# A change to a kernel

A Trainium2 kernel in raw Bass. Each change is traced through the code before it is run; then its result is given, and at the end why.

## The inputs

From the reference program:

~~~python
kernel_name = 'mk_recurrent_d2_jaxref_r8_5fe01c'
~~~

The reference program's inputs, by name, type and shape:

~~~text
L0_attn_x: float32 [32, 256, 128]
L0_attn_time_decay: float32 [128, 1]
L0_attn_time_first: float32 [128, 1]
L0_attn_time_mix: float32 [1, 1, 128]
L0_attn_Wk: float32 [128, 128]
L0_attn_Wv: float32 [128, 128]
L0_attn_Wr: float32 [128, 128]
L0_attn_Wo: float32 [128, 128]
L0_ffn_k0: bool [256, 512]
L0_ffn_k1: bool [512, 512]
L0_ffn_k2: bool [512, 128]
L0_ffn_s0: float32 []
L0_ffn_s1: float32 []
L0_ffn_s2: float32 []
L1_attn_W_in: float32 [128, 512]
L1_attn_conv_w: float32 [256, 1, 4]
L1_attn_conv_b: float32 [256]
L1_attn_W_x: float32 [256, 288]
L1_attn_W_dt: float32 [16, 256]
L1_attn_b_dt: float32 [256]
L1_attn_W_out: float32 [256, 128]
L1_ffn_shared_up: float32 [2, 64, 128]
L1_ffn_shared_down: float32 [2, 128, 64]
L1_ffn_routed_up: float32 [16, 64, 128]
L1_ffn_routed_down: float32 [16, 128, 64]
L1_ffn_router_w: float32 [16, 128]
~~~

## The kernel

This version passes the check below. Parts that the changes do not touch are left out, as marked.

~~~python
from contextlib import ExitStack
import math
import concourse.bass as bass
from concourse import mybir
ALU = mybir.AluOpType
ACT = mybir.ActivationFunctionType
AX = mybir.AxisListType
F32 = mybir.dt.float32
F16 = mybir.dt.float16
BF16 = mybir.dt.bfloat16
U8 = mybir.dt.uint8
P = 128
EPS = 1e-5
ARENA = 25 * 1024
WK_EPS = 1e-9
K_CAP = 60.0
SP_CAP = 30.0
XS = 2.0 ** 11
W0S = 2.0 ** -4
W1S = 2.0 ** -9
FS = 4.0 * 2.0 ** 2
ZS = 2.0 ** -21
SEM_NAMES = """
# ... lines 24 to 33 left out
def build(nc, A, out):
    B, T, C = A["L0_attn_x"].shape
    SEQ = 512 // T
    N = SEQ * T
    J = N // P
    G = B * T // N
    F = A["L0_ffn_k0"].shape[1]
    FC = F // P
    POOLED = 2
    DI = A["L1_attn_W_in"].shape[1] // 2
    IC = DI // P
    DS = A["L1_attn_W_dt"].shape[0]
    TAPS = A["L1_attn_conv_w"].shape[2]
    NR, E, _ = A["L1_ffn_routed_up"].shape
    NS = A["L1_ffn_shared_up"].shape[0]
    TOP_K = 4
    UC = (NS + NR) * E // P
    RC = NR * E // P
    assert G % 2 == 0
    GP = 3
    GV = RC - GP
    I_IN, I_UP, I_RW, I_WX, I_DT, I_CW, I_CB = range(7)
    NSC = 7
    XC_S, C_FAC, B_FAC, D_FAC = range(4)
    x_d = A["L0_attn_x"].rearrange("b t c -> (b t) c").rearrange("(g p j) c -> g p (j c)", p=P, j=J)
    out_d = out.rearrange("b t c -> (b t) c").rearrange("(g p j) c -> g p (j c)", p=P, j=J)
    with ExitStack() as ctx:
        def sb(name, shape, dt=F32):
            return ctx.enter_context(nc.sbuf_tensor(name, shape, dt))
        sem = {n: ctx.enter_context(nc.semaphore(n)) for n in SEM_NAMES}
        bank = [ctx.enter_context(nc.psum_tensor(f"bank{i}", [P, 512], F32)) for i in range(8)]
# ... lines 65 to 97 left out
        upH = sb("upH", [P, UC * P], F16)
        upL = sb("upL", [P, UC * P], F16)
        rwH = sb("rwH", [P, NR], F16)
        rwL = sb("rwL", [P, NR], F16)
        w_inH = sb("w_inH", [P, 2 * DI], F16)
        w_inL = sb("w_inL", [P, 2 * DI], F16)
# ... lines 104 to 107 left out
        xinv = sb("xinv", [P, 3])
# ... lines 109 to 123 left out
        xn = sb("xn", [P, J, P])
        xh = sb("xh", [P, N], F16)
        xl = sb("xl", [P, N], F16)
        thf = sb("thf", [P, N])
        gp = sb("gp", [P, N])
        sg = sb("sg", [P, N])
        prev = sb("prev", [P, SEQ, T])
# ... lines 131 to 135 left out
        def tile(layer, shape, dt=F32):
            size = math.prod(shape[1:]) * (2 if dt in (F16, BF16) else 4) // 4
            flat = arena[0:shape[0], used[layer]:used[layer] + size]
            used[layer] += size
            flat = flat if dt == F32 else flat.bitcast(dt)
            names = "abcd"[:len(shape) - 1]
            if len(names) == 1:
                return flat
            return flat.rearrange(f"p ({' '.join(names)}) -> p {' '.join(names)}", **dict(zip(names, shape[1:])))
# ... lines 145 to 180 left out
        cr = tile(1, [P, IC, N])
        bx = tile(1, [P, IC, N])
        H = tile(1, [P, IC, N])
        yb = tile(1, [P, IC, N])
# ... lines 185 to 211 left out
        WQ_ALL, WA_ALL, WK_ALL, WB_ALL = (16 * len(w) for w in (loads_q, loads_a, loads_k, loads_b))
# ... lines 213 to 218 left out
        UB, NB = len(up_b), len(up_b) + len(dn_b)
        assert len(up_b[-1]) == 2 and len(dn_b[-1]) == 1
        b_T, b_K, b_V, b_RX, b_Z0, b_Z1, b_S, b_F = bank
        q_T, q_Q, _, _, _, _, q_S, q_F = bank
        q_D = (bank[2], bank[3])
        q_U = (bank[4], bank[5])
        b_Z = ((b_K, b_V, b_Z0, b_Z1), (b_Z0, b_Z1, b_Z0, b_Z1))
        block = ctx.enter_context(nc.Block())
        def after(eng, semaphore, value):
            if not (isinstance(value, int) and value <= 0):
                eng.wait_ge(semaphore, value)
        def has(n):
            return not isinstance(n, int) or 0 <= n < G
        def at_most(n):
            return min(n, G) if isinstance(n, int) else n
        def bodies(eng, body, between={}):
            def peeled(n):
                body(n)
                if n in between:
                    between[n]()
            for n in range(3):
                peeled(n)
            with eng.Fori(3, G - 1) as n:
                body(n)
            for n in range(G - 1, G + 2):
                peeled(n)
        def paired(eng, body):
            for n in range(3):
                body(n, n % 2)
            with eng.Fori(0, (G - 4) // 2) as i:
                body(2 * i + 3, 1)
                body(2 * i + 4, 0)
            for n in range(G - 1, G + 2):
                body(n, n % 2)
        TAP_ORDER = ((0, 0), (0, 1), (1, 0), (0, 2), (1, 1), (1, 2))
        CONV_AT = {kt: i + 1 for i, kt in enumerate(TAP_ORDER)}
        CONV_DONE = [CONV_AT[k, TAPS - 2] for k in range(IC)]
        def xs_of(n):
            return x_all[:, bass.ds(n * N, N)]
        def seqs(ap):
            return ap.rearrange("p (s t) -> p s t", s=SEQ)
        @block.sync
        def _(sp):
            sp.dma_start(xs_of(0), x_d[0]).then_inc(sem["x_loaded"], 16)
            for dst, src in loads_q:
                sp.dma_start(dst, src).then_inc(sem["wq_loaded"], 16)
            sp.wait_ge(sem["x_loaded"], 16)
            sp.dma_start(xs_of(1), x_d[1]).then_inc(sem["x_loaded"], 16)
            sp.wait_ge(sem["rank_clear"], 2)
            for dst, src in loads_b:
                sp.dma_start(dst, src, allow_slow_non_contiguous=dst.shape[1] == IC).then_inc(sem["wb_loaded"], 16)
            with sp.Fori(2, G) as n:
                sp.wait_ge(sem["x_loaded"], n * 16)
                sp.dma_start(xs_of(n), x_d[bass.ds(n, 1)].rearrange("g p f -> (g p) f")).then_inc(sem["x_loaded"], 16)
            def store(n):
                sp.wait_ge(sem["b_out"], n + 1)
                dst = out_d[n] if isinstance(n, int) else out_d[bass.ds(n, 1)].rearrange("g p f -> (g p) f")
                sp.dma_start(dst, xs_of(n)).then_inc(sem["stored"], 16)
            for n in range(3):
                store(n)
            with sp.Fori(3, G) as n:
                store(n)
            sp.wait_ge(sem["stored"], 16 * G)
        @block.gpsimd
        def _(pool):
# ... lines 284 to 308 left out
            def normalise(n, ph):
                for step in range(3):
                    normalise_step(n, ph, step)
# ... lines 312 to 347 left out
            def spread_of_rows(n):
                pool.wait_ge(sem["b_stat"], n + 1)
                g.tensor_tensor(ve[:, :], mv[:, :, 1], epsc[:, :], ALU.add).then_inc(sem["b_vareps"], 1)
                pool.wait_ge(sem["b_vareps"], n + 1)
                g.tensor_tensor(rstd[:, :], ve[:, :], neghalf[:, :], ALU.pow).then_inc(sem["b_rstd"], 1)
            def constants():
                pool.wait_ge(sem["absmax_ready"], NSC)
                g.partition_all_reduce(amax[:, :], amax[:, :], P, bass.bass_isa.ReduceOp.max).then_inc(sem["absmax_all"], 1)
            bodies(pool, layer0, {1: constants, G - 1: lambda: spread_of_rows(0)})
            def spread_gates(n):
                wide = [P, J, NR, P // NR]
                pool.wait_ge(sem["b_gt"], n + 1)
                pool.wait_ge(sem["b_rs"], n + 1)
                after(pool, sem["b_gtT"], n)
                g.tensor_tensor(gx[:, :, :, :], gt[:, :, :].unsqueeze(3).to_broadcast(wide),
                                rs[:, :].unsqueeze(2).unsqueeze(3).to_broadcast(wide), ALU.mult).then_inc(sem["b_gx"], 1)
            def layer1(n):
                f, m = n, n - 1
                if has(m):
                    for c in range(GV, RC):
                        pool.wait_ge(sem["b_act"], UC * m + c + 2)
                        after(pool, sem["b_down"], UC * m)
                        pool.wait_ge(sem["b_gate"], m + 1)
                        g.tensor_tensor(prod[:, c, :], act[:, c + 1, :], gate[:, :], ALU.mult).then_inc(sem["b_actp"], 1)
                if has(f) and has(f + 1):
                    spread_of_rows(f + 1)
                if has(f):
                    spread_gates(f)
                if has(m):
                    for k in range(IC):
                        pool.wait_ge(sem["b_cr"], IC * m + k + 1)
                        pool.wait_ge(sem["b_scan"], IC * m + k + 1)
                        after(pool, sem["b_s"], m)
                        g.tensor_tensor(yb[:, k, :], H[:, k, :], cr[:, k, :], ALU.mult).then_inc(sem["b_y"], 1)
            bodies(pool, layer1)
        @block.scalar
        def _(actv):
# ... lines 385 to 390 left out
            actv.wait_ge(sem["chan_ready"], 1)
            a.activation(tch[:, 1:2], tch[:, 0:1], ACT.Exp, scale=-1.0).then_inc(sem["chan_ready"], 1)
            a.activation(tch[:, 2:3], chan[:, 1:2], ACT.Exp).then_inc(sem["chan_ready"], 1)
            actv.wait_ge(sem["mix_ready"], 1)
            def high(layer, n, j):
                actv.wait_ge(sem[("a_z0", "a_z1")[layer]], FC * n + j + 1)
                if layer:
                    after(actv, sem["a_f"], n)
                src = b_Z[layer][j][:, :]
                if layer and j < POOLED:
                    after(actv, sem["a_low"], POOLED * n)
                    a.activation(relu[:, j, :], src, ACT.Relu).then_inc(sem["a_relu"], 1)
                    actv.wait_ge(sem["a_relu"], POOLED * n + j + 1)
                    src = relu[:, j, :]
                a.activation(hh[:, layer, j, :], src, ACT.Relu).then_inc(sem[("a_hi0", "a_hi1")[layer]], 1)
            def layer0(n):
                f, m = n, n - 1
                if has(f):
                    actv.wait_ge(sem["a_xnT"], f + 1)
                    after(actv, sem["a_xm"], f)
                    a.activation(prev[:, :, 1:T], seqs(b_T[:, :])[:, :, 0:T - 1], ACT.Copy,
                                 scale=tch[:, 3:4]).then_inc(sem["a_prev"], 1)
                    after(actv, sem["a_z0"], FC * f)
                    a.activation(xh[:, :], b_T[:, :], ACT.Copy, scale=XS).then_inc(sem["a_xh"], 1)
# ... lines 415 to 429 left out
                if has(f):
                    actv.wait_ge(sem["a_kv"], f + 1)
                    after(actv, sem["a_wkv"], f)
                    a.activation(kvc[:, :], kv[:, :], ACT.Copy, scale=tch[:, 2:3]).then_inc(sem["a_kvc"], 1)
                    actv.wait_ge(sem["a_r"], f + 1)
                    a.activation(thr[:, :], b_RX[:, :], ACT.Tanh, scale=0.5).then_inc(sem["a_thr"], 1)
                    high(0, f, 0)
                    actv.wait_ge(sem["a_thr"], f + 1)
                    after(actv, sem["a_ysr"], f)
                    a.activation(sr[:, :], thr[:, :], ACT.Copy, scale=0.5, bias=0.5).then_inc(sem["a_sr"], 1)
                    high(0, f, 1)
                    high(0, f, 2)
                    high(0, f, 3)
                if has(m):
                    actv.wait_ge(sem["a_f"], m + 1)
                    after(actv, sem["a_gp"], m)
                    if isinstance(m, int) and m == 0:
                        actv.wait_ge(sem["const_done"], 1)
                    a.activation(thf[:, :], b_F[:, :], ACT.Tanh, scale=c3[:, 2:3]).then_inc(sem["a_thf"], 1)
            def weights():
                turned_high(0)
                actv.wait_ge(sem["scales_ready"], 1)
                for i in range(UB):
                    actv.wait_ge(sem["prep_turned"], i + 1)
                    w = min(UC * P - 4 * i * P, 4 * P)
                    last = a.activation(upH[:, 4 * i * P:4 * i * P + w], (b_K, b_V)[i % 2][:, 0:w], ACT.Copy,
                                        scale=wsc[:, I_UP:I_UP + 1])
                    if i == UB - 1:
                        last = a.activation(rwH[:, :], (b_K, b_V)[i % 2][:, w:w + NR], ACT.Copy, scale=wsc[:, I_RW:I_RW + 1])
                    last.then_inc(sem["prep_high"], 1)
            def turned_high(n):
                actv.wait_ge(sem["b_xnT"], n + 1)
                after(actv, sem["b_up"], UC * n)
                a.activation(xh[:, :], q_T[:, :], ACT.Copy, scale=XS).then_inc(sem["b_xh"], 1)
            bodies(actv, layer0, {G: weights})
            GELU_SET, EXP_SET, SILU_SET = "gelu_and_others", "natural_log_exp_and_others", "silu_and_others"
            def layer1(n, par):
                f, m, t = n, n - 1, n - 2
                def gates_out():
                    actv.wait_ge(sem["b_gtT"], m + 1)
                    after(actv, sem["b_actg"], GV * m)
                    after(actv, sem["b_actp"], GP * m)
                    a.activation(gate[:, :], q_Q[:, :], ACT.Copy).then_inc(sem["b_gate"], 1)
                def ffn_silu():
                    actv.wait_ge(sem["b_down"], UC * (t + 1))
                    after(actv, sem["b_sg"], t)
                    a.activation(gp[:, :], q_F[:, :], ACT.Silu).then_inc(sem["b_g"], 1)
                def conv_input(k):
                    actv.wait_ge(sem["b_xin"], IC * f + k + 1)
                    after(actv, sem["b_conv"], IC * f * (TAPS - 1))
                    after(actv, sem["b_xc"], IC * f)
                    a.activation(u[:, k, :], q_U[k][:, :], ACT.Identity, scale=cws[:, k, TAPS - 1:TAPS],
                                 bias=cb[:, k:k + 1]).then_inc(sem["b_u0"], 1)
                def res_silu(k):
                    actv.wait_ge(sem["b_res"], IC * f + k + 1)
                    if has(t):
                        actv.wait_ge(sem["b_cr"], IC * t + k + 1)
                    a.activation(r[:, par, k, :], (q_T, q_S)[k][:, :], ACT.Silu,
                                 scale=xinv[:, I_IN:I_IN + 1]).then_inc(sem["b_r"], 1)
                def high_z():
                    actv.wait_ge(sem["b_z"], m + 1)
                    after(actv, sem["b_b"], m)
                    a.activation(z[:, :], q_D[0][:, :], ACT.Copy, scale=ZS).then_inc(sem["b_zh"], 1)
                def step_size(k):
                    actv.wait_ge(sem["b_d"], IC * m + k + 1)
                    after(actv, sem["b_delta"], IC * m)
                    a.activation(xdt[:, k, :], q_D[1 - k][:, :], ACT.Identity, scale=fac[:, D_FAC:D_FAC + 1],
                                 bias=bdt[:, k:k + 1]).then_inc(sem["b_xdt"], 1)
                def conv_silu(k):
                    actv.wait_ge(sem["b_conv"], IC * f * (TAPS - 1) + CONV_DONE[k])
                    if has(t):
                        actv.wait_ge(sem["b_bx"], IC * t + IC)
                    a.activation(xc[:, par, k, :], u[:, k, :], ACT.Silu).then_inc(sem["b_xc"], 1)
                def exponential(k):
                    actv.wait_ge(sem["b_xdt"], IC * m + k + 1)
                    a.activation(e_[:, k, :], xdt[:, k, :], ACT.Exp).then_inc(sem["b_e"], 1)
                def logarithm(k):
                    actv.wait_ge(sem["b_em"], IC * m + k + 1)
                    a.activation(e_[:, k, :], e_[:, k, :], ACT.Ln, bias=1.0).then_inc(sem["b_ln"], 1)
                def high_xc(k):
                    actv.wait_ge(sem["b_xc"], IC * f + k + 1)
                    after(actv, sem["b_c"], IC * f)
                    a.activation(xch[:, k, :], xc[:, par, k, :], ACT.Copy, scale=fac[:, XC_S:XC_S + 1]).then_inc(sem["b_xch"], 1)
                def gelu(c):
                    actv.wait_ge(sem["b_up"], UC * f + c + 1)
                    if has(m):
                        if c > GV:
                            actv.wait_ge(sem["b_actp"], GP * m + c - GV)
                        elif c:
                            actv.wait_ge(sem["b_actg"], GV * m + c)
                        else:
                            actv.wait_ge(sem["b_down"], UC * m + 1)
                    a.activation(act[:, c, :], q_U[c % 2][:, :], ACT.Gelu, scale=xinv[:, I_UP:I_UP + 1]).then_inc(sem["b_act"], 1)
                if has(m):
                    gates_out()
                if has(t):
                    ffn_silu()
                if has(f):
                    conv_input(0)
                    conv_input(1)
                if has(m):
                    high_z()
                    step_size(0)
                if has(f):
                    res_silu(0)
# ... lines 535 to 544 left out
                if has(f):
                    actv.wait_ge(sem["b_lg"], f + 1)
                    after(actv, sem["b_gt"], f)
                    a.activation(pe_[:, :, 0:NR], lg[:, :, :], ACT.Exp, scale=xinv[:, I_RW:I_RW + 1]).then_inc(sem["b_pe"], 1)
                    high_xc(0)
                if has(m):
# ... lines 551 to 556 left out
                    high_xc(1)
                    for c in range(2, UC):
                        gelu(c)
                if has(f) and has(f + 1):
                    turned_high(f + 1)
                a.preload_act_table_set(SILU_SET)
            a.preload_act_table_set(SILU_SET)
            paired(actv, layer1)
        @block.vector
        def _(dve):
            v = nc.vector
            steps = [0]
            def link(ins):
                steps[0] += 1
                ins.then_inc(sem["chain"], 1)
                dve.wait_ge(sem["chain"], steps[0])
            def row_stats(n):
                for j in range(J):
                    last = v.bn_stats(st[:, j, :], x_all[:, bass.ds(n * N + j * P, P)])
                last.then_inc(sem["bn_done"], 1)
            def row_moments(ready):
                for j in range(J):
                    last = v.bn_aggr(mv[:, j, :], st[:, j, :])
                last.then_inc(ready, 1)
# ... lines 581 to 584 left out
            def links(*instructions):
                for ins in instructions:
                    steps[0] += 1
                    ins.then_inc(sem["chain"], 1)
                dve.wait_ge(sem["chain"], steps[0])
            dve.wait_ge(sem["wa_loaded"], WA_ALL)
            v.tensor_scalar(tch[:, 3:4], chan[:, 2:3], -1.0, 1.0, ALU.mult, ALU.add).then_inc(sem["mix_ready"], 1)
# ... lines 592 to 608 left out
            def low(layer, n, j):
                dve.wait_ge(sem[("a_hi0", "a_hi1")[layer]], FC * n + j + 1)
                v.scalar_tensor_tensor(hl[:, layer, j, :], b_Z[layer][j][:, :], 0.0, hh[:, layer, j, :],
                                       ALU.max, ALU.subtract).then_inc(sem[("a_lo0", "a_lo1")[layer]], 1)
# ... lines 613 to 674 left out
            def magnitudes():
                flat = "p a b -> p (a b)"
                dve.wait_ge(sem["wb_loaded"], WB_ALL)
                dve.wait_ge(sem["const_ready"], 9)
                for i, w in ((I_IN, w_in[:, :]), (I_UP, up_n[:, :, :].rearrange(flat)), (I_RW, rw_n[:, :]),
                             (I_WX, wx[:, :, :].rearrange(flat)), (I_DT, wdt[:, :]),
                             (I_CW, cw[:, :, :].rearrange(flat)), (I_CB, cb[:, :])):
                    v.tensor_reduce(amax[0:w.shape[0], i:i + 1], w, AX.X, ALU.max,
                                    apply_absolute_value=True).then_inc(sem["absmax_ready"], 1)
            def col(t, i):
                return t[:, i:i + 1]
# ... lines 686 to 688 left out
                def pow2_of(dst, src):
                    return v.tensor_scalar(dst.bitcast(mybir.dt.int32), src.bitcast(mybir.dt.int32), 0x7F800000,
                                           None, ALU.bitwise_and)
# ... lines 692 to 716 left out
                def halves(high, low, src, factor):
                    link(v.tensor_scalar(high, src, factor, None, ALU.mult))
                    return v.scalar_tensor_tensor(low, src, factor, high, ALU.mult, ALU.subtract)
# ... lines 720 to 751 left out
                        last = v.scalar_tensor_tensor(rwL[:, :], ps[:, w:w + NR], col(wsc, I_RW), rwH[:, :],
                                                      ALU.mult, ALU.subtract)
                    last.then_inc(sem["prep_out"], 1)
            def turned_low(n):
                dve.wait_ge(sem["b_xh"], n + 1)
                after(dve, sem["b_up"], UC * n)
                v.scalar_tensor_tensor(xl[:, :], q_T[:, :], XS, xh[:, :], ALU.mult, ALU.subtract).then_inc(sem["b_xl"], 1)
            def normalised(n):
                dve.wait_ge(sem["b_rstd"], n + 1)
                after(dve, sem["b_xnT"], n)
                for j in range(J):
                    last = v.tensor_scalar(xn[:, j, :], x_all[:, bass.ds(n * N + j * P, P)], mv[:, j, 0:1],
                                           rstd[:, j:j + 1], ALU.subtract, ALU.mult)
                last.then_inc(sem["b_xn"], 1)
# ... lines 766 to 780 left out
            def gates(n):
                dve.wait_ge(sem["b_rep"], n + 1)
                v.tensor_tensor(gt[:, :, :], pe_[:, :, 0:NR], rep[:, :, 0:NR], ALU.subtract).then_inc(sem["b_gt"], 1)
            def conv(n, k, t):
                if t == 0:
                    dve.wait_ge(sem["b_u0"], IC * n + k + 1)
                else:
                    dve.wait_ge(sem["b_conv"], IC * n * (TAPS - 1) + CONV_AT[k, t - 1])
                back = TAPS - 1 - t
                uk = seqs(u[:, k, :])[:, :, back:]
                v.scalar_tensor_tensor(uk, seqs(q_U[k][:, :])[:, :, 0:T - back], cws[:, k, t:t + 1], uk, ALU.mult, ALU.add)\
                    .then_inc(sem["b_conv"], 1)
            def layer1(n, par):
                f, m, t = n, n - 1, n - 2
                ahead = has(f) and has(f + 1)
                def gated(c):
                    dve.wait_ge(sem["b_act"], UC * m + c + 2)
                    after(dve, sem["b_down"], UC * m)
                    dve.wait_ge(sem["b_gate"], m + 1)
                    v.tensor_tensor(prod[:, c, :], act[:, c + 1, :], gate[:, :],
                                    ALU.mult).then_inc(sem["b_actg"], 1)
                def low_z():
                    dve.wait_ge(sem["b_zh"], m + 1)
                    v.scalar_tensor_tensor(z[32:64, :], q_D[0][32:64, :], ZS, z[32:64, :], ALU.mult,
                                           ALU.subtract).then_inc(sem["b_zl"], 1)
                def cap(k):
                    dve.wait_ge(sem["b_e"], IC * m + k + 1)
                    v.tensor_scalar(e_[:, k, :], e_[:, k, :], math.exp(SP_CAP), None, ALU.min).then_inc(sem["b_em"], 1)
                def softplus(k):
                    dve.wait_ge(sem["b_ln"], IC * m + k + 1)
                    v.tensor_tensor(delta[:, k, :], xdt[:, k, :], e_[:, k, :], ALU.max).then_inc(sem["b_delta"], 1)
                def output_weight(k):
                    dve.wait_ge(sem["b_c"], IC * m + k + 1)
                    dve.wait_ge(sem["b_r"], IC * m + k + 1)
                    after(dve, sem["b_y"], IC * m)
                    v.scalar_tensor_tensor(cr[:, k, :], q_D[1 - k][:, :], fac[:, C_FAC:C_FAC + 1], r[:, 1 - par, k, :],
                                           ALU.mult, ALU.mult).then_inc(sem["b_cr"], 1)
                def low_xc(k):
                    dve.wait_ge(sem["b_xch"], IC * f + k + 1)
                    v.scalar_tensor_tensor(xcl[:, k, :], xc[:, par, k, :], fac[:, XC_S:XC_S + 1], xch[:, k, :],
                                           ALU.mult, ALU.subtract).then_inc(sem["b_xcl"], 1)
                def scan_input(k):
                    v.scalar_tensor_tensor(bx[:, k, :], q_T[:, :], fac[:, B_FAC:B_FAC + 1], xc[:, 1 - par, k, :],
                                           ALU.mult, ALU.mult).then_inc(sem["b_bx"], 1)
                def state(k):
                    dve.wait_ge(sem["b_bx"], IC * m + k + 1)
                    dve.wait_ge(sem["b_delta"], IC * m + k + 1)
                    after(dve, sem["b_y"], IC * m)
                    for s in range(SEQ):
                        w = slice(s * T, (s + 1) * T)
                        last = v.tensor_tensor_scan(H[:, k, w], delta[:, k, w], bx[:, k, w], 0.0, ALU.mult, ALU.add)
                    last.then_inc(sem["b_scan"], 1)
                if ahead:
                    if isinstance(f, int) and f == G - 2:
                        dve.wait_ge(sem["a_x1"], G)
                    row_stats(f + 1)
                if has(t):
                    dve.wait_ge(sem["b_g"], t + 1)
                    dve.wait_ge(sem["b_s"], t + 1)
                    after(dve, sem["b_sgT"], t)
                    v.tensor_tensor(sg[:, :], q_S[:, :], gp[:, :], ALU.mult).then_inc(sem["b_sg"], 1)
                if has(f):
                    lp = q_Q[:, 0:J * NR].rearrange("p (j r) -> p j r", r=NR)
                    if ahead:
                        dve.wait_ge(sem["bn_done"], G + f + 2)
# ... lines 846 to 849 left out
                if has(f):
                    dve.wait_ge(sem["b_mx"], f + 1)
                    after(dve, sem["b_pe"], f)
                    v.tensor_tensor(lg[:, :, :], lp, mx[:, :].unsqueeze(2).to_broadcast([P, J, NR]),
                                    ALU.subtract).then_inc(sem["b_lg"], 1)
                if has(m):
                    gated(0)
                if has(f):
                    for k, tap in TAP_ORDER[:3]:
                        conv(f, k, tap)
                if has(m):
                    low_z()
                if has(f):
                    for k, tap in TAP_ORDER[3:]:
                        conv(f, k, tap)
                if ahead:
                    normalised(f + 1)
                if has(m):
                    gated(1)
                    gated(2)
                    output_weight(0)
                    gated(3)
                    cap(0)
                    cap(1)
                    output_weight(1)
# ... lines 875 to 878 left out
                    dve.wait_ge(sem["b_sgT"], t + 1)
                    v.tensor_tensor(xs_of(t), xs_of(t), q_Q[:, :], ALU.add).then_inc(sem["b_out"], 1)
                if has(m):
                    gated(4)
                    dve.wait_ge(sem["b_b"], m + 1)
                    scan_input(0)
                    scan_input(1)
                    softplus(0)
                    softplus(1)
                    state(0)
                    state(1)
                if has(f):
                    low_xc(0)
                    low_xc(1)
                if ahead:
                    turned_low(f + 1)
            paired(dve, layer1)
        @block.tensor
        def _(pe):
            def mm(ps, lhsT, rhs, start=True, stop=True):
                return nc.tensor.matmul(ps, lhsT, rhs, start=start, stop=stop)
            def split3(ps, wh, wl, h, l):
                mm(ps, wh, h, True, False)
                mm(ps, wh, l, False, False)
                return mm(ps, wl, h, False, True)
            def turn_rows(ps):
                for j in range(J):
                    last = nc.tensor.transpose(ps[:, j::J], xn[:, j, :], ident[:, :])
                return last
            def turn_back(ps):
                for j in range(J):
                    last = nc.tensor.transpose(ps[:, j * P:(j + 1) * P], sg[:, j::J], ident[:, :])
                return last
# ... lines 912 to 916 left out
            def layer0(n):
                f, m, t = n, n - 1, n - 2
                def hidden0(j):
                    if j < 2:
                        pe.wait_ge(sem[("a_ek", "a_kv")[j]], f + 1)
                    elif has(m):
                        pe.wait_ge(sem["a_lo1"], (FC - POOLED) * m + j - POOLED + 1)
                    mm(b_Z[0][j][:, :], w0[:, j * P:(j + 1) * P], xh[:, :], True, False)
                    mm(b_Z[0][j][:, :], w0[:, j * P:(j + 1) * P], xl[:, :], False, True).then_inc(sem["a_z0"], 1)
                def hidden1(j):
                    if j < 2:
                        pe.wait_ge(sem["a_lo0"], FC * m + FC)
                    else:
                        pe.wait_ge(sem["a_relu"], POOLED * m + j - 1)
                    for k in range(FC):
                        w = w1[:, k, j * P:(j + 1) * P]
                        mm(b_Z[1][j][:, :], w, hh[:, 0, k, :], k == 0, False)
                        last = mm(b_Z[1][j][:, :], w, hl[:, 0, k, :], False, k == FC - 1)
                    last.then_inc(sem["a_z1"], 1)
# ... lines 936 to 979 left out
                if has(m):
                    pe.wait_ge(sem["a_y"], m + 1)
                    after(pe, sem["a_sg"], m)
                    mm(b_S[:, :], wsqT[:, 3, :], ya[:, :]).then_inc(sem["a_s"], 1)
            def weights():
                pe.wait_ge(sem["b_xn"], 1)
                turn_rows(q_T).then_inc(sem["b_xnT"], 1)
                for i, batch in enumerate(batches):
                    if i >= 2:
                        pe.wait_ge(sem["prep_out"], i - 1)
                    col = 0
                    for src, width in batch:
                        rows, cols = src.shape[0], src.shape[1]
                        last = nc.tensor.transpose((b_K, b_V)[i % 2][0:cols, col:col + rows], src, ident[0:rows, 0:rows])
                        col += rows
                    last.then_inc(sem["prep_turned"], 1)
            bodies(pe, layer0, {G: weights})
            def xc_product(ps, wh, wl, i):
                w = slice(i * P, (i + 1) * P)
                for k in range(IC):
                    mm(ps[:, :], wh[:, k, w], xch[:, k, :], k == 0, False)
                    mm(ps[:, :], wh[:, k, w], xcl[:, k, :], False, False)
                    last = mm(ps[:, :], wl[:, k, w], xch[:, k, :], False, k == IC - 1)
                return last
            def layer1(n, par):
                f, m, t = n, n - 1, n - 2
                def product_in(ps, i):
                    w = slice(i * P, (i + 1) * P)
                    return split3(ps[:, :], w_inH[:, w], w_inL[:, w], xh[:, :], xl[:, :])
                def conv_in(i):
                    if has(m):
                        pe.wait_ge(sem["b_act"], UC * m + UC - 1 + i)
                    product_in(q_U[i], i).then_inc(sem["b_xin"], 1)
                def residual_in(i):
                    if i == 0:
                        after(pe, sem["b_bx"], IC * m)
                    elif has(t):
                        pe.wait_ge(sem["b_sg"], t + 1)
                    product_in((q_T, q_S)[i], IC + i).then_inc(sem["b_res"], 1)
                def low_rank():
                    after(pe, sem["b_cr"], IC * m)
                    for k in range(IC):
                        mm(q_D[0][:, :], s1W[:, k, :], xch[:, k, :], k == 0, False)
                        last = mm(q_D[0][:, :], s1W[:, k, :], xcl[:, k, :], False, k == IC - 1)
                    last.then_inc(sem["b_z"], 1)
                def steps(i):
                    pe.wait_ge(sem["b_zl"], m + 1)
                    mm(q_D[1 - i][:, :], s2W[:, i * P:(i + 1) * P], z[:, :]).then_inc(sem["b_d"], 1)
                def output_weights(i):
                    pe.wait_ge(sem["b_xdt"], IC * m + i + 1)
                    xc_product(q_D[1 - i], wcH, wcL, i).then_inc(sem["b_c"], 1)
                def expert_in(c):
                    if c >= 2:
                        pe.wait_ge(sem["b_act"], UC * f + c - 1)
                    else:
                        pe.wait_ge(sem["b_conv"], IC * f * (TAPS - 1) + CONV_DONE[c])
                    w = slice(c * P, (c + 1) * P)
                    split3(q_U[c % 2][:, :], upH[:, w], upL[:, w], xh[:, :], xl[:, :]).then_inc(sem["b_up"], 1)
                def expert_out(c):
                    if c > GV:
                        pe.wait_ge(sem["b_actp"], GP * m + c - GV)
                    elif c:
                        pe.wait_ge(sem["b_actg"], GV * m + c)
                    else:
                        pe.wait_ge(sem["b_act"], UC * m + 1)
                        after(pe, sem["b_g"], m)
                    h = prod[:, c - 1, :] if c else act[:, 0, :]
                    mm(q_F[:, :], dnT[:, c * P:(c + 1) * P], h, c == 0, c == UC - 1).then_inc(sem["b_down"], 1)
                def gates_turned():
                    pe.wait_ge(sem["b_gx"], f + 1)
                    pe.wait_ge(sem["b_lg"], f + 1)
                    if has(t):
                        pe.wait_ge(sem["b_out"], t + 1)
                    for j in range(J):
                        last = nc.tensor.transpose(q_Q[:, j::J], gx[:, j, :, :].rearrange("p r i -> p (r i)"), ident[:, :])
                    last.then_inc(sem["b_gtT"], 1)
                if has(f):
                    pe.wait_ge(sem["b_xl"], f + 1)
                    conv_in(0)
                    conv_in(1)
                    after(pe, sem["b_gate"], f)
                    for j in range(J):
                        ps = q_Q[:, j * NR:(j + 1) * NR]
                        mm(ps, xh[:, j::J], rwH[:, :], True, False)
                        mm(ps, xl[:, j::J], rwH[:, :], False, False)
                        last = mm(ps, xh[:, j::J], rwL[:, :], False, True)
                    last.then_inc(sem["b_rout"], 1)
                if has(m):
                    pe.wait_ge(sem["b_xcl"], IC * m + IC)
                    low_rank()
                if has(f):
                    residual_in(0)
                    residual_in(1)
                if has(t):
                    pe.wait_ge(sem["b_sg"], t + 1)
                    if has(f):
# ... lines 1076 to 1080 left out
                    turn_back(q_Q).then_inc(sem["b_sgT"], 1)
                if has(m):
                    expert_out(0)
                    steps(0)
                    steps(1)
                    expert_out(1)
                    output_weights(0)
                    output_weights(1)
                    if has(f):
                        pe.wait_ge(sem["b_r"], IC * f + 1)
                    else:
                        pe.wait_ge(sem["b_bx"], IC * m)
                    mm(q_T[:, :], s2B[:, :], z[:, :]).then_inc(sem["b_b"], 1)
                    expert_out(2)
                    expert_out(3)
# ... lines 1096 to 1099 left out
                for c in range(2, UC):
# ... lines 1101 to 1103 left out
                        expert_out(c)
                    if has(f) and c == 5:
                        gates_turned()
                    if has(f) and has(f + 1) and c == 6:
                        pe.wait_ge(sem["b_xn"], f + 2)
                        if has(m):
                            pe.wait_ge(sem["b_bx"], IC * m + IC)
                        else:
                            pe.wait_ge(sem["b_r"], IC * f + 1)
                        turn_rows(q_T).then_inc(sem["b_xnT"], 1)
                if has(m):
                    pe.wait_ge(sem["b_y"], IC * m + IC)
                    if has(f):
                        pe.wait_ge(sem["b_r"], IC * f + IC)
                    for k in range(IC):
                        last = mm(q_S[:, :], w_out[:, k, :], yb[:, k, :], k == 0, k == IC - 1)
                    last.then_inc(sem["b_s"], 1)
            pe.wait_ge(sem["a_x1"], G)
            pe.wait_ge(sem["prep_out"], NB)
            pe.wait_ge(sem["prep_sbuf"], 1)
            paired(pe, layer1)
_INS = ["L0_attn_x", "L0_attn_time_decay", "L0_attn_time_first", "L0_attn_time_mix", "L0_attn_Wk", "L0_attn_Wv",
# ... lines 1126 to 1129 left out
def kernel(**inputs):
# ... lines 1131 to 1136 left out
    for name in _INS:
# ... lines 1138 to 1141 left out
        args[name] = nc.dram_tensor(f"in_{name}", a.shape, _mybir.dt.from_np(a.dtype), kind="ExternalInput").ap()
    out = nc.dram_tensor("out_0", inputs["L0_attn_x"].shape, F32, kind="ExternalOutput").ap()
# ... lines 1144 to 1147 left out
~~~

## The check

Each version is built for the chip and then run in the instruction-level simulator with its race detector on. The run must end, and the outputs must be finite and agree with the reference within bounds. A version can fail by a data race, a semaphore race, a deadlock, NaN or inf, wrong values, a read of memory that it has not written, or a refusal by the build. The simulator fills memory that was never written with NaN and refuses most reads of bytes that still belong to an earlier tile.

## Change 1, to the kernel above

~~~diff
--- before.py
+++ after.py
@@ -124,6 +124,8 @@
         xn = sb("xn", [P, J, P])
         xh = sb("xh", [P, N], F16)
         xl = sb("xl", [P, N], F16)
+        xh_ = sb("xh_", [P, N], F16)
+        xl_ = sb("xl_", [P, N], F16)
         thf = sb("thf", [P, N])
         gp = sb("gp", [P, N])
         sg = sb("sg", [P, N])
@@ -364,7 +366,7 @@
             def layer1(n):
                 f, m = n, n - 1
                 if has(m):
-                    for c in range(GV, RC):
+                    for c in range(GP):
                         pool.wait_ge(sem["b_act"], UC * m + c + 2)
                         after(pool, sem["b_down"], UC * m)
                         pool.wait_ge(sem["b_gate"], m + 1)
@@ -373,12 +375,6 @@
                     spread_of_rows(f + 1)
                 if has(f):
                     spread_gates(f)
-                if has(m):
-                    for k in range(IC):
-                        pool.wait_ge(sem["b_cr"], IC * m + k + 1)
-                        pool.wait_ge(sem["b_scan"], IC * m + k + 1)
-                        after(pool, sem["b_s"], m)
-                        g.tensor_tensor(yb[:, k, :], H[:, k, :], cr[:, k, :], ALU.mult).then_inc(sem["b_y"], 1)
             bodies(pool, layer1)
         @block.scalar
         def _(actv):
@@ -457,18 +453,18 @@
                     if i == UB - 1:
                         last = a.activation(rwH[:, :], (b_K, b_V)[i % 2][:, w:w + NR], ACT.Copy, scale=wsc[:, I_RW:I_RW + 1])
                     last.then_inc(sem["prep_high"], 1)
-            def turned_high(n):
+            def turned_high(n, par=0, ps=q_T):
                 actv.wait_ge(sem["b_xnT"], n + 1)
-                after(actv, sem["b_up"], UC * n)
-                a.activation(xh[:, :], q_T[:, :], ACT.Copy, scale=XS).then_inc(sem["b_xh"], 1)
+                after(actv, sem["b_up"], UC * (n - 1))
+                a.activation((xh, xh_)[par][:, :], ps[:, :], ACT.Copy, scale=XS).then_inc(sem["b_xh"], 1)
             bodies(actv, layer0, {G: weights})
             GELU_SET, EXP_SET, SILU_SET = "gelu_and_others", "natural_log_exp_and_others", "silu_and_others"
             def layer1(n, par):
                 f, m, t = n, n - 1, n - 2
                 def gates_out():
-                    actv.wait_ge(sem["b_gtT"], m + 1)
-                    after(actv, sem["b_actg"], GV * m)
-                    after(actv, sem["b_actp"], GP * m)
+                    actv.wait_ge(sem["b_gtT"], f + 1)
+                    after(actv, sem["b_actg"], GV * f)
+                    after(actv, sem["b_actp"], GP * f)
                     a.activation(gate[:, :], q_Q[:, :], ACT.Copy).then_inc(sem["b_gate"], 1)
                 def ffn_silu():
                     actv.wait_ge(sem["b_down"], UC * (t + 1))
@@ -513,22 +509,21 @@
                 def gelu(c):
                     actv.wait_ge(sem["b_up"], UC * f + c + 1)
                     if has(m):
-                        if c > GV:
-                            actv.wait_ge(sem["b_actp"], GP * m + c - GV)
+                        if c > GP:
+                            actv.wait_ge(sem["b_actg"], GV * m + c - GP)
                         elif c:
-                            actv.wait_ge(sem["b_actg"], GV * m + c)
+                            actv.wait_ge(sem["b_actp"], GP * m + c)
                         else:
                             actv.wait_ge(sem["b_down"], UC * m + 1)
-                    a.activation(act[:, c, :], q_U[c % 2][:, :], ACT.Gelu, scale=xinv[:, I_UP:I_UP + 1]).then_inc(sem["b_act"], 1)
-                if has(m):
-                    gates_out()
+                    a.activation(act[:, c, :], q_U[(c + 1) % 2][:, :], ACT.Gelu, scale=xinv[:, I_UP:I_UP + 1]).then_inc(sem["b_act"], 1)
                 if has(t):
                     ffn_silu()
+                if has(m):
+                    high_z()
                 if has(f):
                     conv_input(0)
                     conv_input(1)
                 if has(m):
-                    high_z()
                     step_size(0)
                 if has(f):
                     res_silu(0)
@@ -557,8 +552,9 @@
                     high_xc(1)
                     for c in range(2, UC):
                         gelu(c)
-                if has(f) and has(f + 1):
-                    turned_high(f + 1)
+                        if c == 5 and has(f + 1):
+                            turned_high(f + 1, 1 - par, q_D[1])
+                    gates_out()
                 a.preload_act_table_set(SILU_SET)
             a.preload_act_table_set(SILU_SET)
             paired(actv, layer1)
@@ -752,10 +748,10 @@
                         last = v.scalar_tensor_tensor(rwL[:, :], ps[:, w:w + NR], col(wsc, I_RW), rwH[:, :],
                                                       ALU.mult, ALU.subtract)
                     last.then_inc(sem["prep_out"], 1)
-            def turned_low(n):
+            def turned_low(n, par=0, ps=q_T):
                 dve.wait_ge(sem["b_xh"], n + 1)
-                after(dve, sem["b_up"], UC * n)
-                v.scalar_tensor_tensor(xl[:, :], q_T[:, :], XS, xh[:, :], ALU.mult, ALU.subtract).then_inc(sem["b_xl"], 1)
+                after(dve, sem["b_up"], UC * (n - 1))
+                v.scalar_tensor_tensor((xl, xl_)[par][:, :], ps[:, :], XS, (xh, xh_)[par][:, :], ALU.mult, ALU.subtract).then_inc(sem["b_xl"], 1)
             def normalised(n):
                 dve.wait_ge(sem["b_rstd"], n + 1)
                 after(dve, sem["b_xnT"], n)
@@ -830,6 +826,11 @@
                         w = slice(s * T, (s + 1) * T)
                         last = v.tensor_tensor_scan(H[:, k, w], delta[:, k, w], bx[:, k, w], 0.0, ALU.mult, ALU.add)
                     last.then_inc(sem["b_scan"], 1)
+                def output(k):
+                    dve.wait_ge(sem["b_cr"], IC * m + k + 1)
+                    dve.wait_ge(sem["b_scan"], IC * m + k + 1)
+                    after(dve, sem["b_s"], m)
+                    v.tensor_tensor(yb[:, k, :], H[:, k, :], cr[:, k, :], ALU.mult).then_inc(sem["b_y"], 1)
                 if ahead:
                     if isinstance(f, int) and f == G - 2:
                         dve.wait_ge(sem["a_x1"], G)
@@ -839,6 +840,8 @@
                     dve.wait_ge(sem["b_s"], t + 1)
                     after(dve, sem["b_sgT"], t)
                     v.tensor_tensor(sg[:, :], q_S[:, :], gp[:, :], ALU.mult).then_inc(sem["b_sg"], 1)
+                if has(m):
+                    low_z()
                 if has(f):
                     lp = q_Q[:, 0:J * NR].rearrange("p (j r) -> p j r", r=NR)
                     if ahead:
@@ -852,23 +855,19 @@
                     after(dve, sem["b_pe"], f)
                     v.tensor_tensor(lg[:, :, :], lp, mx[:, :].unsqueeze(2).to_broadcast([P, J, NR]),
                                     ALU.subtract).then_inc(sem["b_lg"], 1)
-                if has(m):
-                    gated(0)
                 if has(f):
                     for k, tap in TAP_ORDER[:3]:
                         conv(f, k, tap)
-                if has(m):
-                    low_z()
                 if has(f):
                     for k, tap in TAP_ORDER[3:]:
                         conv(f, k, tap)
                 if ahead:
                     normalised(f + 1)
                 if has(m):
-                    gated(1)
-                    gated(2)
+                    gated(GP)
+                    gated(GP + 1)
                     output_weight(0)
-                    gated(3)
+                    gated(GP + 2)
                     cap(0)
                     cap(1)
                     output_weight(1)
@@ -879,19 +878,22 @@
                     dve.wait_ge(sem["b_sgT"], t + 1)
                     v.tensor_tensor(xs_of(t), xs_of(t), q_Q[:, :], ALU.add).then_inc(sem["b_out"], 1)
                 if has(m):
-                    gated(4)
                     dve.wait_ge(sem["b_b"], m + 1)
                     scan_input(0)
                     scan_input(1)
+                    gated(GP + 3)
+                    gated(GP + 4)
                     softplus(0)
                     softplus(1)
                     state(0)
                     state(1)
+                    output(0)
+                    output(1)
                 if has(f):
                     low_xc(0)
                     low_xc(1)
                 if ahead:
-                    turned_low(f + 1)
+                    turned_low(f + 1, 1 - par, q_D[1])
             paired(dve, layer1)
         @block.tensor
         def _(pe):
@@ -1003,9 +1005,10 @@
                 return last
             def layer1(n, par):
                 f, m, t = n, n - 1, n - 2
+                XH, XL = (xh, xh_)[par], (xl, xl_)[par]
                 def product_in(ps, i):
                     w = slice(i * P, (i + 1) * P)
-                    return split3(ps[:, :], w_inH[:, w], w_inL[:, w], xh[:, :], xl[:, :])
+                    return split3(ps[:, :], w_inH[:, w], w_inL[:, w], XH[:, :], XL[:, :])
                 def conv_in(i):
                     if has(m):
                         pe.wait_ge(sem["b_act"], UC * m + UC - 1 + i)
@@ -1032,14 +1035,14 @@
                     if c >= 2:
                         pe.wait_ge(sem["b_act"], UC * f + c - 1)
                     else:
-                        pe.wait_ge(sem["b_conv"], IC * f * (TAPS - 1) + CONV_DONE[c])
+                        pe.wait_ge(sem["b_conv"], IC * f * (TAPS - 1) + CONV_DONE[1 - c])
                     w = slice(c * P, (c + 1) * P)
-                    split3(q_U[c % 2][:, :], upH[:, w], upL[:, w], xh[:, :], xl[:, :]).then_inc(sem["b_up"], 1)
+                    split3(q_U[(c + 1) % 2][:, :], upH[:, w], upL[:, w], XH[:, :], XL[:, :]).then_inc(sem["b_up"], 1)
                 def expert_out(c):
-                    if c > GV:
-                        pe.wait_ge(sem["b_actp"], GP * m + c - GV)
+                    if c > GP:
+                        pe.wait_ge(sem["b_actg"], GV * m + c - GP)
                     elif c:
-                        pe.wait_ge(sem["b_actg"], GV * m + c)
+                        pe.wait_ge(sem["b_actp"], GP * m + c)
                     else:
                         pe.wait_ge(sem["b_act"], UC * m + 1)
                         after(pe, sem["b_g"], m)
@@ -1053,6 +1056,9 @@
                     for j in range(J):
                         last = nc.tensor.transpose(q_Q[:, j::J], gx[:, j, :, :].rearrange("p r i -> p (r i)"), ident[:, :])
                     last.then_inc(sem["b_gtT"], 1)
+                if has(m):
+                    pe.wait_ge(sem["b_xcl"], IC * m + IC)
+                    low_rank()
                 if has(f):
                     pe.wait_ge(sem["b_xl"], f + 1)
                     conv_in(0)
@@ -1060,15 +1066,16 @@
                     after(pe, sem["b_gate"], f)
                     for j in range(J):
                         ps = q_Q[:, j * NR:(j + 1) * NR]
-                        mm(ps, xh[:, j::J], rwH[:, :], True, False)
-                        mm(ps, xl[:, j::J], rwH[:, :], False, False)
-                        last = mm(ps, xh[:, j::J], rwL[:, :], False, True)
+                        mm(ps, XH[:, j::J], rwH[:, :], True, False)
+                        mm(ps, XL[:, j::J], rwH[:, :], False, False)
+                        last = mm(ps, XH[:, j::J], rwL[:, :], False, True)
                     last.then_inc(sem["b_rout"], 1)
-                if has(m):
-                    pe.wait_ge(sem["b_xcl"], IC * m + IC)
-                    low_rank()
                 if has(f):
                     residual_in(0)
+                if has(m):
+                    steps(0)
+                    steps(1)
+                if has(f):
                     residual_in(1)
                 if has(t):
                     pe.wait_ge(sem["b_sg"], t + 1)
@@ -1081,8 +1088,6 @@
                     turn_back(q_Q).then_inc(sem["b_sgT"], 1)
                 if has(m):
                     expert_out(0)
-                    steps(0)
-                    steps(1)
                     expert_out(1)
                     output_weights(0)
                     output_weights(1)
@@ -1104,13 +1109,10 @@
                         expert_out(c)
                     if has(f) and c == 5:
                         gates_turned()
-                    if has(f) and has(f + 1) and c == 6:
+                    if has(f) and has(f + 1) and c == 4:
                         pe.wait_ge(sem["b_xn"], f + 2)
-                        if has(m):
-                            pe.wait_ge(sem["b_bx"], IC * m + IC)
-                        else:
-                            pe.wait_ge(sem["b_r"], IC * f + 1)
-                        turn_rows(q_T).then_inc(sem["b_xnT"], 1)
+                        after(pe, sem["b_cr"], IC * (m + 1))
+                        turn_rows(q_D[1]).then_inc(sem["b_xnT"], 1)
                 if has(m):
                     pe.wait_ge(sem["b_y"], IC * m + IC)
                     if has(f):
~~~

### Trace

1. Hunks in order.
- SBUF adds `xh_`, `xl_`, each [128, N] F16.
- Pool `layer1`: gating moves to prod 0..2 (`range(GP)`), and the `yb` products (`b_y`) go.
- ACT: `turned_high` takes par and ps, with its `b_up` wait one group looser. `gates_out` indexes f and moves to the end of the `has(f)` work. `gelu` waits are swapped and it reads `q_U[(c+1)%2]`. `high_z` moves ahead of `conv_input`. `turned_high(f+1, 1-par, q_D[1])` moves after gelu(5).
- DVE: `turned_low` changes likewise, `output(k)` is new, `low_z` is earlier, and gated runs 3..7.
- PE: XH/XL by par, swapped `expert_in` banks and `CONV_DONE[1 - c]`, swapped `expert_out` waits, `low_rank` first, `steps` between the residuals, and `turn_rows(q_D[1])` at c==4.

2. Constants. DVE gated formerly five indices 0..4 and Pool three, so GV=5, GP=3, RC=8, UC=9 (`act[:, c+1]` with act 0 shared). `len(up_b[-1]) == 2` agrees: 9 mod 4 leaves one block plus rw. Now Pool does prod 0,1,2 and DVE GP..GP+4 = 3..7. All eight are covered once, and `b_actp`/`b_actg` still gain 3 and 5 per group.

3. Do the gelu and expert_out waits match? act[c] is consumed by prod[c-1]. c=1..3 waits `b_actp` 3m+c, which is Pool prod c-1. c=4 waits `b_actg` 5m+1, which is gated(3); c=8 waits 5m+5, gated(7). The same holds in `expert_out`, which reads prod[c-1]. Both match.

4. q_U parity. With 9 chunks, gelu(7) reads q_U[0] and gelu(8) reads q_U[1]. `conv_in(0)` writes q_U[0] after `b_act` 9m+8 (gelu 7); `conv_in(1)` writes q_U[1] after 9m+9. Formerly q_U[0] was last read by gelu(8), with cover from `b_xl` behind a late `turned_high`. That cover is gone, and the swap replaces it exactly. `expert_in(0)` writes q_U[1] and waits CONV_DONE[1]=6; `expert_in(1)` writes q_U[0] and waits CONV_DONE[0]=4. These are the last conv readers of each bank. For c>=2, `b_act` 9f+c-1 is gelu(c-2), the same bank.

5. Double buffer. `turned_high(1, 1, q_D[1])` at n=0 writes `xh_`, which body n=1 (par 1) reads. In the Fori, bodies 3,4 carry par 1,0, and G is even, so n=G-1 has par 1. Overwriting the buffer of group n needs group n-2's readers done: `b_up` 9(n-1) is reached when expert_in(8) of n-2 completes. The Trainium skill says matmuls complete in program order, so the router and product matmuls are done too. Group 0 uses `xh`/`xl` by the defaults and body(0,0). The call site of `turned_low(0)` is left out; the defaults keep it as it was.

6. Is bank 3 (q_D[1]) free at c==4 of body n? Its users for m are steps(0), step_size(0), output_weights(0) and output_weight(0). `after(pe, b_cr, IC*(m+1))` waits for both DVE reads, and output_weights waited on `b_xdt`. At n=0 the value is 0: bank 3 was b_RX in layer 0, and PE waited `a_x1` at G. The ACT read waits `b_xnT`; the DVE read waits `b_xh`. The next PE write there is steps(0) in body n+1, after `b_xl` f+1. For n=G no turn follows the one waited on at G-1. Ordered.

7. Removed waits before turning into q_T: `b_bx` and, at n=0, `b_r`. Can `residual_in(0)` of n=1 overwrite q_T while res_silu(0) of n=0 reads it? `after(b_bx, 0)` is no wait. But PE has passed `b_act` 9 and `b_xl` 2, both behind later ACT instructions than res_silu(0), and ACT is strict FIFO. For a middle n, `b_bx` IC*m covers the scan_input readers, and the `b_b` matmul waits `b_r`. At n=0 q_T held group 0's turn, and `b_xl` 1 precedes residual_in. No race is found.

8. `low_rank` first. It writes bank 2 after `b_cr` IC*m, the previous output_weight(1); xch/xcl are ready by `b_xcl`. It no longer follows `b_xl`, but the turn is in bank 3. high_z waits `b_z`; low_z waits `b_zh`; steps(1) overwrites bank 2 only after `b_zl`. z is rewritten by high_z after `b_b` m.

9. gates_out for f. It writes gate after `b_actg` 5f and `b_actp` 3f, when all readers of group m are done. Readers wait `b_gate` m+1. The q_Q read is guarded by `b_gtT` f+1, and the next router write by `b_gate` f. In the tail, `turn_back(q_Q)` at n=G relies on left-out lines; `b_gate` reaches G earlier than before, so an old wait still holds.

10. gated(0) moved from in front of the convs. Did its `b_gate` wait protect gt and rs from an overwrite while Pool reads them? The router matmuls wait `b_gate` f, which follows `b_gtT`, which follows `b_gx`. The printed `b_lg` work reads router output, whose `b_rout` wait would sit in left-out lines. gated(3) still waits `b_gate` m+1 later in the body.

11. `output(k)` on DVE. RAW on H and cr is waited by `b_scan` and `b_cr`, own-engine semaphores with real waits. yb WAR is covered by `b_s` m. `b_y` now rises from DVE alone, since the Pool block is gone; state and output_weight wait IC*m, already met. PE waits IC*m+IC. Operands are SBUF fp32, which is legal.

12. Cycle search, middle body n.
- PE low_rank needs the previous body's `b_xcl`. ACT ffn_silu needs old `b_down`, then high_z. DVE sg needs `b_g`, `b_s`, then low_z.
- PE conv_in, router and residual_in(0) come next, and steps(0) needs `b_zl`. ACT conv_input and step_size(0) follow, then res_silu(0).
- PE residual_in(1) needs `b_sg`; expert_out(1) needs Pool; output_weights need `b_xdt`; the `b_b` matmul needs `b_r`.
- DVE output_weight(1) gives `b_cr`, later scan_input, gated(6), gated(7). PE reaches the `b_b` matmul before any expert_out above 3, so gated(6), which sits behind `b_b`, blocks nothing earlier.
- PE c==4 needs `b_xn` f+2: normalised comes before gated(3), and its `b_rstd` from Pool needs old acts, the gate and `b_stat` f+2, which DVE's row_moments raises ahead of normalised. gelu(4), (5) need gated(3), (4), both before output_weight(0). turned_high then needs PE c==4 only.
- gates_out needs `b_gtT` from c==5, which needs `b_gx` and `b_out` t+1, neither behind gates_out of f.
The left-out ACT and DVE stretches are unchanged. No cycle is found.

13. Space: 2 × 1 KiB per partition more. The total cannot be formed from the printed lines.

14. Weighing. No fault is found. The riskiest new access is turning group f+1 into q_D[1] in mid-body; `after(pe, sem["b_cr"], IC * (m + 1))` closes its start and the `b_xl` f+1 wait ahead of steps(0) its end. The lost cover over q_U[0] is made good by the parity swap. Residual risk lies in left-out lines and in SBUF space. The forecast is a pass.

Verdict before the run: it passes the check (chance of passing: 86 in 100).

### Result

The version passed the check. It also gave the right result on a Trainium2 chip.

## Why change 1 passed

A near version failed with a data race:

~~~text
PsumBankConflict: PSUM bank conflict (core 0): Activation READ(bank4) and the earlier PE WRITE(bank4) both use PSUM bank 4, partitions 0-31, and nothing orders them: the earlier instruction is PE instruction #1053 and engine Activation is only synchronized with PE instructions through #1046.
Prior Instruction I-3182 :  PE Matmult out=[dt.float32@bank4_set:[[512, 128], [1, 512]]] in=[dt.float16@xh__set:[[512, 128], [1, 512]], dt.float16@w_inL_set:[[512, 128], [1, 128]]] start_tensor_calc=False stop_tensor_calc=True tile_size=(128, 128) tile_position=(0, 0)  update:S[b_xin]++1
[cut]
~~~

From that version to this one:

~~~diff
--- before.py
+++ after.py
@@ -516,5 +516,5 @@
                         else:
                             actv.wait_ge(sem["b_down"], UC * m + 1)
-                    a.activation(act[:, c, :], q_U[c % 2][:, :], ACT.Gelu, scale=xinv[:, I_UP:I_UP + 1]).then_inc(sem["b_act"], 1)
+                    a.activation(act[:, c, :], q_U[(c + 1) % 2][:, :], ACT.Gelu, scale=xinv[:, I_UP:I_UP + 1]).then_inc(sem["b_act"], 1)
                 if has(t):
                     ffn_silu()
@@ -1036,7 +1036,7 @@
                         pe.wait_ge(sem["b_act"], UC * f + c - 1)
                     else:
-                        pe.wait_ge(sem["b_conv"], IC * f * (TAPS - 1) + CONV_DONE[c])
+                        pe.wait_ge(sem["b_conv"], IC * f * (TAPS - 1) + CONV_DONE[1 - c])
                     w = slice(c * P, (c + 1) * P)
-                    split3(q_U[c % 2][:, :], upH[:, w], upL[:, w], XH[:, :], XL[:, :]).then_inc(sem["b_up"], 1)
+                    split3(q_U[(c + 1) % 2][:, :], upH[:, w], upL[:, w], XH[:, :], XL[:, :]).then_inc(sem["b_up"], 1)
                 def expert_out(c):
                     if c > GP:
~~~

The riskiest place is PSUM bank 4, `q_U[0]`, between groups. `conv_in(0)` waits `UC * m + UC - 1`, that is 9m+8, so only gelu(0) to gelu(7) have finished.

In the near version gelu(c) read `q_U[c % 2]`, so gelu(8) also read bank 4. Nothing ordered it against the next group's product. The message fits. The PE write reads `xh__set` and `w_inL_set`, has `stop_tensor_calc=True` and updates `b_xin`, so it is the end of a `conv_in(0)` with par 1. The Activation read is likely gelu(8) of the preceding group; the message does not name it.

The starting kernel also had `q_U[c % 2]`, but there `turned_high(f + 1)` followed every gelu on ACT. PE's wait on `b_xl`, behind `b_xh`, therefore covered gelu(8). With the turn after gelu(5), that cover ends.

Now `q_U[(c + 1) % 2]` puts gelu(7) on bank 4 and gelu(8) on bank 5, matching the waits 9m+8 and 9m+9. `CONV_DONE[1 - c]` gives 6 for chunk 0 on bank 5 and 4 for chunk 1 on bank 4, the last conv reads there.

The rule, from the message and the Trainium skill's PSUM page: two engines' accesses to one bank and quadrant must be ordered.

The trace in hindsight. The forecast was right. Step 4 decided it: it counted gelu(7) against 9m+8, gelu(8) against 9m+9, named the lost `b_xl` cover and found CONV_DONE 6 and 4. Step 12 lists `b_xn` for the turn at c==4 without the `b_cr` wait; step 6 has that wait.

The parts of steps 5, 9, 10 and 12 that rest on left-out lines, and the unformed SBUF total of step 13, were open. The passing run settles them for the build and the simulator. The chip run gave the right result, which shows no hang on that run.

To carry over. When an instruction that happened to fence a PSUM bank's last reader moves earlier on its queue, recount which chunk is last on each bank, with an odd chunk count especially, against the semaphore value the next writer waits for.
